# A change to a kernel

A Trainium2 kernel in raw Bass. Each change is traced through the code before it is run; then its result is given, and at the end why.

## The inputs

From the reference program:

~~~python
kernel_name = 'mk_flamingo_gated_d1_seqx_r4_2eb7bf'
~~~

The reference program's inputs, by name, type and shape:

~~~text
x: float32 [16, 256, 512]
ctx_2048: float32 [16, 256, 512]
g_xattn: float32 [1]
g_ffn: float32 [1]
L0_xattn_Wq: float32 [512, 2048]
L0_xattn_Wk: float32 [512, 2048]
L0_xattn_Wv: float32 [512, 2048]
L0_xattn_Wo: float32 [2048, 512]
L0_ffn_w_gate: float32 [2048, 512]
L0_ffn_w_up: float32 [2048, 512]
L0_ffn_w_down: float32 [512, 2048]
L0_ffn_ln_weight: float32 [2048]
~~~

## The kernel

This version passes the check below. Parts that the changes do not touch are left out, as marked.

~~~python
from contextlib import ExitStack
import numpy as np
import concourse.bass as bass
from concourse import mybir
F32 = mybir.dt.float32
F16 = mybir.dt.float16
BF16 = mybir.dt.bfloat16
I32 = mybir.dt.int32
U32 = mybir.dt.uint32
ALU = mybir.AluOpType
ACT = mybir.ActivationFunctionType
AX = mybir.AxisListType
ALL_MAX = bass.bass_isa.ReduceOp.max
ALL_ADD = bass.bass_isa.ReduceOp.add
P = 128
HI, LO = 0, 1
PAIRS = ((HI, HI), (HI, LO), (LO, HI))
LN_EPS, QUANT_EPS, RMS_EPS = 1e-5, 1e-5, 1e-6
QP = 127.0
MAGIC = 1.5 * 2.0 ** 23
EXP_BITS = 0x7F800000
TOP = 14
LN_SCALE = 2.0 ** 11
PROJ_SCALE = 2.0 ** -24
V_SCALE = 2.0 ** -19
# ... lines 26 to 32 stand in the diff
    NH = HD_ALL // HD
    NT = S // P
    KT = D // P
    Q = 4
# ... lines 37 to 53 stand in the diff
        xcT = sb("xcT", [P, 2, 2, 2, KT, S], F16)
        xraw = sb("xraw", [P, NT, D], F32)
        craw = sb("craw", [P, NT, D], F32)
        resid = sb("resid", [P, NT, D], F32)
        split = sb("split", [P, NT, 2, D], F16)
        QK = sb("QK", [P, 2, 2, 2 * S], F16)
        Pf = sb("Pf", [P, 2, NT, S], F32)
        Ps = sb("Ps", [P, 2, 2, NT, S], F16)
        PT = sb("PT", [P, 2, NT, S], F16)
        ident = sb("ident", [P, P], F16)
# ... lines 64 to 68 left out
        gsb = sb("gsb", [P, 2], F32)
        kqk = sb("kqk", [P, 2], F32)
        cmax = sb("cmax", [P, 4], F32)
        bscl = sb("bscl", [P, 8], F32)
# ... lines 73 to 81 left out
        ps = [ctx.enter_context(nc.psum_tensor(f"ps{i}", [P, 512], F32)) for i in range(8)]
        QKp, Sp, PTp, Op, MISC = ps[0:2], ps[2:4], ps[4], ps[5], ps[6:8]
        PTp16 = PTp[:, :].bitcast(F16)
        w_in = {n: [sem(f"w_in_{n}{c}") for c in range(4)] for n in "vkq"}
        wo_in = [sem(f"wo_in{slot}") for slot in range(2)]
        wpart_done, wsq_done, wtot_done = sem("wpart_done"), sem("wsq_done"), sem("wtot_done")
# ... lines 88 to 91 left out
        gate_in, gate_tanh, konst_a, konst_done = sem("gate_in"), sem("gate_tanh"), sem("konst_a"), sem("konst_done")
        ident_zero, ident_done, power_done = sem("ident_zero"), sem("ident_done"), sem("power_done")
        x_in, c_in, resid_in, x1_out = sem("x_in"), sem("c_in"), sem("resid_in"), sem("x1_out")
# ... lines 95 to 99 left out
        qk_done, qk_hi, qk_lo = sem("qk_done"), sem("qk_hi"), sem("qk_lo")
        v_done, v_hi, v_lo = sem("v_done"), sem("v_hi"), sem("v_lo")
        s_done, mx_done, nb_done, exp_done = sem("s_done"), sem("mx_done"), sem("nb_done"), sem("exp_done")
        ssc_done, rinv_done, p_hi, p_lo = sem("ssc_done"), sem("rinv_done"), sem("p_hi"), sem("p_lo")
        pt_done, pt_out, pv_done, o_hi, o_lo = (sem(n) for n in ("pt_done", "pt_out", "pv_done", "o_hi", "o_lo"))
        y_done, y_out = sem("y_done"), sem("y_out")
        dve_passed, pool_passed = sem("dve_passed"), sem("pool_passed")
# ... lines 107 to 109 left out
        x1_tiles = x1.rearrange("b (t p) d -> b p t d", p=P)
        w_dram = {n: w.rearrange("(t p) n -> p t n", p=P) for n, w in (("k", wk), ("q", wq), ("v", wv))}
        wo_dram = wo.rearrange("(h p) n -> p h n", p=P)
        ORDER = "vkqo"
        CHUNKS, CW = 4, KT * 512
# ... lines 115 to 126 left out
        def wait(e, s, v):
            if not isinstance(v, int) or v > 0:
                e.wait_ge(s, v)
# ... lines 130 to 150 left out
        NALL = NB * NH
# ... lines 152 to 156 left out
        def _(sp):
# ... lines 158 to 168 left out
            def store_x1(b):
                wait(sp, y_out, NT * (b + 1))
                sp.dma_start(x1_tiles[b], resid[:, :, :]).then_inc(x1_out, 16)
            def load_weight(n):
                for c in range(CHUNKS):
                    if n == "q":
                        sp.wait_ge(whi_done, c + 1)
                        sp.wait_ge(wlo_done, c + 1)
                    sp.dma_start(staged(n, c), w_dram[n][:, :, c * 512:(c + 1) * 512]).then_inc(w_in[n][c], 16)
            load_x(0)
            load_c(0)
            sp.dma_start(gsb[:, 0:1], gate.rearrange("(a n) -> a n", a=1).to_broadcast([P, 1])).then_inc(gate_in, 16)
# ... lines 181 to 183 left out
            for s in range(2 * CHUNKS):
                if 2 <= s < 6:
                    sp.wait_ge(wsq_done, CHUNKS + s - 1)
                elif s >= 6:
                    sp.wait_ge(wo_lo, s - 5)
                c = s % CHUNKS
                sp.dma_start(wo_slot(s).rearrange("p (h n) -> p h n", h=Q), wo_dram[:, c * Q:(c + 1) * Q, :]).then_inc(wo_in[s % 2], 16)
# ... lines 191 to 196 left out
            with sp.Fori(1, NB - 2) as b:
                load_x(b + 2)
                load_c(b + 2)
                store_x1(b - 1)
                load_resid(b)
# ... lines 202 to 212 stand in the diff
            nc.gpsimd.affine_select(out=ident[:, :], in_=ident[:, :], compare_op=ALU.not_equal, fill=1.0, base=0,
                                    pattern=[[-1, P]], channel_multiplier=1).then_inc(ident_done, 1)
            pool.wait_ge(power_done, 2)
# ... lines 216 to 219 left out
            def split_x_low(b):
                for t in range(NT):
                    wait(pool, split_hi, 2 * NT * b + t + 1)
                    nc.gpsimd.tensor_tensor(split[:, t, LO, :], xraw[:, t, :], split[:, t, HI, :], ALU.subtract).then_inc(split_lo, 1)
            def ctxt_max(b):
                wait(pool, cexp_done, b)
                wait_apart(pool, cmax_done, b + 1, pool_passed)
                nc.gpsimd.partition_all_reduce(cmax[:, 1:2], cmax[:, 0:1], P, ALL_MAX).then_inc(call_done, 1)
            def weight_bound(j):
                pool.wait_ge(wmax_done, j + 1)
                if ORDER[j] in "kq":
                    nc.gpsimd.partition_all_reduce(wall[:, j:j + 1], wmax[:, j:j + 1], P, ALL_MAX).then_inc(wall_done, 1)
                else:
                    nc.gpsimd.partition_all_reduce(wmax[:, j:j + 1], wmax[:, j:j + 1], P, ALL_ADD).then_inc(wtot_done, 1)
                    pool.wait_ge(wtot_done, j // 3 + 1)
                    nc.gpsimd.tensor_tensor(wall[:, j:j + 1], wmax[:, j:j + 1], power[:, 1:2], ALU.pow).then_inc(wall_done, 1)
            def wo_low(c):
                pool.wait_ge(wo_hi, c + 1)
                nc.gpsimd.tensor_tensor(wo_split(LO, c), wo_slot(c), wo_split(HI, c), ALU.subtract).then_inc(wo_lo, 1)
# ... lines 239 to 253 left out
            wo_low(2)
            x_rstd(2)
            wo_low(3)
# ... lines 257 to 262 stand in the diff
                for t in range(NT):
                    wait(act, xn_done, NT * b + t + 1)
                    wait(act, turned, 2 * NT * b - NT + t + 1)
                    nc.scalar.activation(split[:, t, HI, :], xraw[:, t, :], ACT.Copy).then_inc(split_hi, 1)
            def split_c(b):
                for t in range(NT):
                    wait(act, cscl_done, b + 1)
                    wait(act, turned, 2 * NT * b + t + 1)
                    nc.scalar.activation(split[:, t, HI, :], craw[:, t, :], ACT.Copy, scale=cmax[:, 3:4]).then_inc(split_hi, 1)
            def v_unit(u, group):
                for t in range(NT):
                    wait(act, v_done, NT * u + t + 1)
                    nc.scalar.activation(V[:, HI, t, bass.ds(group * 512, 512)], MISC[t][:, :], ACT.Copy,
                                         scale=V_SCALE).then_inc(v_hi, 1)
            def weight_squares(j, c, junk, junk_free):
                n = ORDER[j]
# ... lines 279 to 285 left out
                nc.scalar.activation(junk, src, ACT.Square, accum_out=wpart[:, j, c:c + 1]).then_inc(wsq_done, 1)
            def split_weight(j, c):
                act.wait_ge(wscl_done, j + 1)
                if j == 2:
                    act.wait_ge(wlo_done, 2 * CHUNKS)
                nc.scalar.activation(split_of(ORDER[j], HI, c), staged(ORDER[j], c), ACT.Copy, scale=wscl[:, j:j + 1]).then_inc(whi_done, 1)
# ... lines 292 to 319 left out
            def softmax(n, i):
                wait(act, nb_done, n + 1)
                wait(act, p_lo, n - 1)
                for t in range(NT):
                    last = nc.scalar.activation(Pf[:, i % 2, t, :], Sp[i % 2][:, t * S:(t + 1) * S], ACT.Exp,
                                                bias=nb_[:, i % 2, t:t + 1], scale=bscl[:, 0:1],
                                                accum_out=ssum[:, i % 2, t:t + 1])
# ... lines 327 to 335 left out
            def o_high(n, h):
                wait(act, pv_done, n + 1)
                nc.scalar.activation(OT[:, bass.ds(h, 1), HI, :].rearrange("p a q -> p (a q)"), Op[:, 0:S], ACT.Copy,
                                     scale=1.0 / PROB_SCALE).then_inc(o_hi, 1)
            def head_step(n, b, k, i, first_quad, with_v):
                live = lambda lag: not first_quad or i >= lag
                quad0 = isinstance(k, int)
                last_batch = isinstance(b, int) and b == NB - 1
                if i > 0:
                    qk_high(n - 1, i - 1)
                if live(4):
                    if i == 0 and not quad0:
                        wait(act, y_done, NT * b)
                        if isinstance(b, int) and b == 0:
                            act.wait_ge(wo_lo, CHUNKS)
# ... lines 351 to 355 left out
                if quad0 and i == 3 and not last_batch:
# ... lines 357 to 359 left out
                if i == 3:
                    qk_high(n, i)
                    if with_v:
                        v_unit(b * NQ + k + 3, 3 if quad0 else k - 1)
                if first_quad and i == 1:
                    split_wo(0)
                    split_wo(1)
                if first_quad and i == 2:
# ... lines 368 to 373 stand in the diff
                    o_high(n - 4, NH - 4 + lag)
                    if lag < 2:
                        softmax(n - 2, n % 2)
# ... lines 377 to 382 stand in the diff
                wait(dve, x_in, 16 * (b + 1))
                for t in range(NT):
                    nc.vector.bn_stats(bn[:, t, :], xraw[:, t, :]).then_inc(bn_done, 1)
                for t in range(NT):
                    wait_apart(dve, bn_done, NT * b + t + 1, dve_passed)
# ... lines 388 to 391 left out
            def norm_x(b):
# ... lines 393 to 395 left out
                for t in range(NT):
                    wait(dve, rs_done, NT * b + t + 1)
                    nc.vector.tensor_scalar(xraw[:, t, :], xraw[:, t, :], mv[:, t, 0:1], rstd[:, t, 1:2],
                                            ALU.subtract, ALU.mult).then_inc(xn_done, 1)
            def power_of_two(src, clipped, exp2, scl, sems, count, floor=TINY):
                all_done, clip_done, e_done, s_done_ = sems
                wait(dve, all_done, count)
                nc.vector.tensor_scalar_max(clipped, src, floor).then_inc(clip_done, 1)
                wait(dve, clip_done, count)
                nc.vector.tensor_scalar(exp2.bitcast(I32), clipped.bitcast(I32), EXP_BITS, None, ALU.bitwise_and).then_inc(e_done, 1)
                wait(dve, e_done, count)
                nc.vector.tensor_scalar(scl.bitcast(I32), exp2.bitcast(I32), -1.0, float((254 + TOP) << 23),
                                        ALU.mult, ALU.add).then_inc(s_done_, 1)
            def ctxt_max(b):
                wait(dve, c_in, 16 * (b + 1))
                nc.vector.tensor_reduce(cmax[:, 0:1], craw[:, :, :], AX.XY, ALU.max, apply_absolute_value=True).then_inc(cmax_done, 1)
# ... lines 412 to 441 left out
            def weight_max(j, c):
                n = ORDER[j]
                dve.wait_ge(w_in[n][c], 16)
                nc.vector.tensor_reduce(wpart[:, j, c:c + 1], w_f32[STAGE[n]][:, c * CW:(c + 1) * CW], AX.X, ALU.max,
                                        apply_absolute_value=True).then_inc(wpart_done, 1)
            def weight_scale(j):
                by_max = ORDER[j] in "kq"
                if by_max:
                    dve.wait_ge(wpart_done, j * CHUNKS)
                else:
                    dve.wait_ge(wsq_done, (j // 3 + 1) * CHUNKS)
                nc.vector.tensor_reduce(wmax[:, j:j + 1], wpart[:, j, :], AX.X, ALU.max if by_max else ALU.add).then_inc(wmax_done, 1)
                power_of_two(wall[:, j:j + 1], bscl[:, 7:8], wexp[:, j:j + 1], wscl[:, j:j + 1],
                             (wall_done, wclip_done, wexp_done, wscl_done), j + 1, TINY if by_max else NORM_FLOOR)
# ... lines 456 to 493 left out
            def row_max(n, i):
                wait(dve, s_done, n + 1)
                nc.vector.tensor_reduce(mx[:, i % 2, :], Sp[i % 2][:, :].rearrange("p (t k) -> p t k", t=NT), AX.X, ALU.max).then_inc(mx_done, 1)
                wait(dve, mx_done, n + 1)
                nc.vector.tensor_scalar(nb_[:, i % 2, :], mx[:, i % 2, :], bscl[:, 1:2], None, ALU.mult).then_inc(nb_done, 1)
            def probabilities(n, i):
# ... lines 500 to 502 left out
                nc.vector.reciprocal(rinv[:, i % 2, :], ssc[:, i % 2, :]).then_inc(rinv_done, 1)
                wait(dve, rinv_done, n + 1)
                wait(dve, pt_done, n - 1)
                for t in range(NT):
                    last = nc.vector.tensor_scalar(Ps[:, i % 2, HI, t, :], Pf[:, i % 2, t, :], rinv[:, i % 2, t:t + 1], None, ALU.mult)
                last.then_inc(p_hi, 1)
                wait(dve, p_hi, n + 1)
                for t in range(NT):
                    last = nc.vector.scalar_tensor_tensor(Ps[:, i % 2, LO, t, :], Pf[:, i % 2, t, :], rinv[:, i % 2, t:t + 1],
                                                          Ps[:, i % 2, HI, t, :], ALU.mult, ALU.subtract)
                last.then_inc(p_lo, 1)
            def qk_low(n, i):
                wait(dve, qk_hi, n + 1)
                nc.vector.scalar_tensor_tensor(QK[:, i % 2, LO, :], QKp[i % 2][:, :], PROJ_SCALE, QK[:, i % 2, HI, :],
                                               ALU.mult, ALU.subtract).then_inc(qk_lo, 1)
            def o_low(n, h):
# ... lines 519 to 530 stand in the diff
                second = not (isinstance(b, int) and b >= NB - 2)
                last_batch = isinstance(b, int) and b == NB - 1
                if i > 0:
                    qk_low(n - 1, i - 1)
# ... lines 535 to 538 left out
                if live(1):
                    if quad0 and i == 1:
# ... lines 541 to 543 left out
                if first_quad:
                    if i == 0:
                        weight_scale(3)
# ... lines 547 to 559 left out
                if quad0 and i == 3:
# ... lines 561 to 572 left out
                    wait(dve, y_out, NT * b)
                    nc.vector.tensor_copy(bscl[:, 2:3], bscl[:, 5:6]).then_inc(oscl_done, 1)
                    if not last_batch:
# ... lines 576 to 578 left out
                if i == 3:
                    qk_low(n, i)
                    if with_v:
                        v_low(b * NQ + k + 3, 3 if quad0 else k - 1)
            def finish():
                for lag in range(LAG + 1):
                    n = NALL + lag
                    o_low(n - 4, NH - 4 + lag)
                    if lag < 2:
# ... lines 588 to 595 stand in the diff
                wait(pe, split_lo, 2 * NT * b + which * NT + t + 1)
                wait(pe, split_hi, 2 * NT * b + which * NT + t + 1)
                wait(pe, tenant[0], tenant[1] + t + 1)
                out = MISC[t][:, :].bitcast(F16)
                for part in (HI, LO):
                    for kt in range(KT):
                        last = nc.tensor.transpose(out[:, (part * KT + kt) * P:(part * KT + kt + 1) * P],
                                                   split[:, t, part, kt * P:(kt + 1) * P], ident[:, :])
                last.then_inc(turned, 1)
            def project(n, b, h, i, side):
                w = w_view["qk"[side]]
                par = b % 2
                for kt in range(KT):
# ... lines 609 to 615 left out
            def v_tiles(u, b, group, tenant):
                par = b % 2
                for t in range(NT):
# ... lines 619 to 626 left out
                    last.then_inc(v_done, 1)
# ... lines 628 to 652 left out
            def output(b, tenant):
                pe.wait_ge(wo_lo, CHUNKS)
                wait(pe, o_lo, NH * (b + 1))
                for t in range(NT):
                    wait(pe, tenant[0], tenant[1] + t + 1)
                    for h in range(NH):
                        for po, pw in PAIRS:
                            last = nc.tensor.matmul(MISC[t][:, :], OT[:, h, po, t * P:(t + 1) * P], wo_view[:, pw, h, :],
                                                    start=(h == 0 and (po, pw) == PAIRS[0]), stop=(h == NH - 1 and (po, pw) == PAIRS[-1]))
                    last.then_inc(y_done, 1)
# ... lines 663 to 670 left out
            def head_step(n, b, k, i, first_quad, with_v):
                live = lambda lag: not first_quad or i >= lag
                quad0 = isinstance(k, int)
                last_batch = isinstance(b, int) and b == NB - 1
# ... lines 675 to 685 left out
                if quad0 and i == 3:
# ... lines 687 to 691 left out
                    project(n, b, h, i, 1).then_inc(qk_done, 1)
                    if not last_batch:
                        turn(b + 1, 1, 1, tenant)
                else:
                    project(n, b, h, i, 1).then_inc(qk_done, 1)
                if live(3):
                    values(n - 3, back(k, i, 3))
                if quad0 and i == 1 and not last_batch:
                    for t in range(NT):
                        turn(b + 1, 0, t, (v_lo, NT * (b * NQ + 2)))
                if i == 3 and with_v:
                    u = b * NQ + k + 3
                    if quad0:
                        v_tiles(u, b, 3, tenant if last_batch else (turned_out, 2 * NT * (b + 1) + NT))
# ... lines 706 to 708 left out
            def finish():
                for lag in range(LAG):
                    n = NALL + lag
                    turn_probs(n - 3, (n - 3) % 2)
                    if lag < 1:
                        scores(n - 1, (n - 1) % 2)
# ... lines 715 to 723 stand in the diff
    NC = I // CH
    GROUP = 8
    XS = 6
    assert (KD, NC, KI) == (4, 4, 16) and TILES % 2 == 0
    with ExitStack() as ctx:
        def sb(name, shape, dt):
# ... lines 730 to 741 stand in the diff
        xq = sb("xq", [P, 2, D], BF16)
# ... lines 743 to 768 stand in the diff
        x_turned, xT_done = sem("x_turned"), sem("xT_done")
        g_done, u_done, silu_done, h_done, sq_done, z_done = (sem(n) for n in ("g_done", "u_done", "silu_done", "h_done", "sq_done", "z_done"))
# ... lines 771 to 778 stand in the diff
        def wait_apart(e, s, v, passed):
            wait(e, s, v)
            e.sem_inc(passed, 1)
        def wait(e, s, v):
            if not isinstance(v, int) or v > 0:
                e.wait_ge(s, v)
# ... lines 785 to 796 left out
        def weight_dst(j, g):
            if j < 2:
                return (wgT, wuT)[j][:, :, g * 2 * P:(g + 1) * 2 * P]
            return wdT[:, 2 * g:2 * g + 2, :]
# ... lines 801 to 803 left out
        def _(sp):
            def load(t):
                wait(sp, stored, 16 * (t - XS + 1))
                sp.dma_start(x1t[:, bass.ds(t % XS, 1), :].rearrange("p a d -> p (a d)"), x1_tiles[bass.ds(t, 1)].rearrange("a p d -> p (a d)")).then_inc(x1_in, 16)
# ... lines 808 to 822 stand in the diff
            with sp.Fori(TILES - XS, TILES) as t:
                store(t)
            sp.wait_ge(stored, 16 * TILES)
        @block.gpsimd
        def _(pool):
            nc.gpsimd.memset(ident[:, :], 0.0).then_inc(ident_zero, 1)
            nc.gpsimd.memset(cst[:, 0:1], MAGIC).then_inc(cst_done, 1)
            nc.gpsimd.memset(cst[:, 1:2], -0.5).then_inc(cst_done, 1)
            nc.gpsimd.memset(cst[:, 2:3], LN_EPS).then_inc(cst_done, 1)
            pool.wait_ge(ident_zero, 1)
# ... lines 833 to 841 stand in the diff
                wait(pool, xs_done["veps"], t + 1)
                nc.gpsimd.tensor_tensor(xst[:, i, 8:9], xst[:, i, 15:16], cst[:, 1:2], ALU.pow).then_inc(xs_done["rstd"], 1)
            def round_x(t, i):
                wait_apart(pool, xs_done["scale"], t + 1, pool_passed)
                nc.gpsimd.tensor_scalar(xc[:, i, :], xc[:, i, :], xst[:, i, 12:13], MAGIC, ALU.mult, ALU.add).then_inc(xs_done["round"], 1)
                wait(pool, x_turned, t - 1)
                wait_apart(pool, xs_done["round"], t + 1, pool_passed)
                nc.gpsimd.tensor_scalar(xq[:, i, :], xc[:, i, :], -MAGIC, None, ALU.add).then_inc(xs_done["int"], 1)
            def hidden_rstd(t, i):
                wait(pool, hs_done["veps"], t + 1)
                nc.gpsimd.tensor_tensor(hst[:, i, 10:11], hst[:, i, 9:10], cst[:, 1:2], ALU.pow).then_inc(hs_done["rstd"], 1)
            def weighted(t, i, c):
# ... lines 854 to 857 left out
                nc.gpsimd.tensor_tensor(z[:, i, c * CH:(c + 1) * CH], hf[:, c % 2, :], lnw[:, c * CH:(c + 1) * CH], ALU.mult).then_inc(z_done, 1)
            def step(t, i, has=(1, 1, 1, 1, 1)):
# ... lines 860 to 866 left out
                if now:
                    weighted(t, i, 1)
                    weighted(t, i, 2)
# ... lines 870 to 881 stand in the diff
        def _(act):
# ... lines 883 to 901 stand in the diff
            def square(t, i, c):
                n = NC * t + c
                wait(act, h_done, n + 1)
# ... lines 905 to 907 left out
                nc.scalar.activation(junk[:, c % 2, :], hf[:, c % 2, :], ACT.Square, accum_out=hst[:, i, 4 + c:5 + c]).then_inc(sq_done, 1)
            def hT_copy(t):
                wait(act, y_done, t)
# ... lines 911 to 916 left out
            def silu(t, i, c):
# ... lines 918 to 920 left out
                if c == 0:
                    wait(act, xs_done["dq"], 2 * t + 2)
                nc.scalar.activation(sg[:, c % 2, :], Gp[c % 2][:, :], ACT.Silu, scale=xdq[:, i, 0:1]).then_inc(silu_done, 1)
# ... lines 924 to 941 left out
                    silu(t, i, 3)
                    square(t, i, 2)
            xT_copy(0, 0)
# ... lines 945 to 973 stand in the diff
                    nc.vector.tensor_copy(weight_dst(j, g), weight_src(g)).then_inc(wturned_dve, 1)
            def x_stats(t, i):
                S_ = xs_done
                col = lambda a: xst[:, i, a:a + 1]
                slot = x1t[:, bass.ds(t % XS, 1), :].rearrange("p a d -> p (a d)")
                wait(dve, x1_in, 16 * (t + 1))
                nc.vector.bn_stats(xst[:, i, 0:6], slot).then_inc(S_["bn"], 1)
            def x_centre(t, i):
                S_ = xs_done
                col = lambda a: xst[:, i, a:a + 1]
                slot = x1t[:, bass.ds(t % XS, 1), :].rearrange("p a d -> p (a d)")
                wait_apart(dve, S_["bn"], t + 1, dve_passed)
                nc.vector.bn_aggr(xst[:, i, 6:8], xst[:, i, 0:6]).then_inc(S_["mv"], 1)
                wait(dve, S_["mv"], t + 1)
                nc.vector.tensor_scalar(xc[:, i, :], slot, col(6), None, ALU.subtract).then_inc(S_["centred"], 1)
            def x_max(t, i):
                S_ = xs_done
                col = lambda a: xst[:, i, a:a + 1]
                wait(dve, S_["centred"], t + 1)
                nc.vector.tensor_reduce(col(9), xc[:, i, :], AX.X, ALU.max, apply_absolute_value=True).then_inc(S_["max"], 1)
            def x_scale(t, i):
                S_ = xs_done
                col = lambda a: xst[:, i, a:a + 1]
                wait(dve, S_["max"], t + 1)
                wait(dve, S_["rstd"], t + 1)
                nc.vector.tensor_scalar(col(10), col(9), col(8), QUANT_EPS, ALU.mult, ALU.max).then_inc(S_["clip"], 1)
                wait(dve, S_["clip"], t + 1)
                nc.vector.reciprocal(col(11), col(10)).then_inc(S_["inv"], 1)
                wait(dve, S_["inv"], t + 1)
                nc.vector.tensor_scalar(col(12), col(11), col(8), QP, ALU.mult, ALU.mult).then_inc(S_["scale"], 1)
            def x_dequant(t, i):
                wait(dve, silu_done, NC * (t - 1))
                wait(dve, xs_done["clip"], t + 1)
                for j in range(2):
                    nc.vector.tensor_scalar(xdq[:, i, j:j + 1], xst[:, i, 10:11], wst[:, j, 4:5], None, ALU.mult).then_inc(xs_done["dq"], 1)
            def hidden(t, i, c):
# ... lines 1010 to 1014 left out
                nc.vector.scalar_tensor_tensor(hf[:, c % 2, :], Up[c % 2][:, :], xdq[:, i, 1:2], sg[:, c % 2, :],
                                               ALU.mult, ALU.mult).then_inc(h_done, 1)
            def z_max(t, i, c):
                wait(dve, z_done, NC * t + c + 1)
                nc.vector.tensor_reduce(hst[:, i, c:c + 1], z[:, i, c * CH:(c + 1) * CH], AX.X, ALU.max, apply_absolute_value=True).then_inc(hs_done["max"], 1)
            def h_sum(t, i):
                S_ = hs_done
                col = lambda a: hst[:, i, a:a + 1]
                wait(dve, sq_done, NC * (t + 1))
                nc.vector.tensor_reduce(col(8), hst[:, i, 4:8], AX.X, ALU.add).then_inc(S_["sum"], 1)
                wait(dve, S_["sum"], t + 1)
                nc.vector.tensor_scalar(col(9), col(8), 1.0 / I, RMS_EPS, ALU.mult, ALU.add).then_inc(S_["veps"], 1)
            def h_max(t, i):
                S_ = hs_done
                wait(dve, S_["max"], NC * (t + 1))
                nc.vector.tensor_reduce(hst[:, i, 11:12], hst[:, i, 0:4], AX.X, ALU.max).then_inc(S_["allmax"], 1)
            def h_scale(t, i):
                S_ = hs_done
                col = lambda a: hst[:, i, a:a + 1]
                wait(dve, S_["allmax"], t + 1)
                wait(dve, S_["rstd"], t + 1)
# ... lines 1036 to 1042 stand in the diff
                wait(dve, hs_done["round"], t + 1)
                wait(dve, h_turned, 2 * (t - 1))
                for half in range(2):
                    cols = slice(half * I // 2, (half + 1) * I // 2)
                    nc.vector.tensor_scalar(hq[:, i, cols], z[:, i, cols], -MAGIC, None, ALU.add).then_inc(hs_done["int"], 1)
            def result(t, i):
                slot = x1t[:, bass.ds(t % XS, 1), :].rearrange("p a d -> p (a d)")
                wait(dve, y_done, t + 1)
                nc.vector.scalar_tensor_tensor(slot, Yp[:, :], hst[:, i, 15:16], slot, ALU.mult, ALU.add).then_inc(y_out, 1)
            def step(t, i, has=(1, 1, 1, 1, 1)):
# ... lines 1053 to 1081 left out
                if now:
                    hidden(t, i, 3)
                if last:
# ... lines 1085 to 1115 stand in the diff
                        pe.wait_ge(wturned_act if g % 2 else wturned_dve, (n - 4) // 2 + 1)
                    dst = ps[g % 4][:, :].bitcast(BF16)
                    for a in range(4):
                        for two in range(2):
                            if j < 2:
                                src, at = t_view[:, 2 * g + two, a * P:(a + 1) * P], a * 2 + two
                            else:
                                src, at = t_view[:, a, (2 * g + two) * P:(2 * g + two + 1) * P], two * 4 + a
                            last = nc.tensor.transpose(dst[:, at * P:(at + 1) * P], src, ident[:, :])
                    last.then_inc(wturned, 1)
            def turn_x(t, i):
                wait(pe, xs_done["int"], t + 1)
                wait(pe, xT_done, t)
                for k in range(KD):
# ... lines 1130 to 1148 left out
            def down(t):
                wait(pe, y_out, t)
# ... lines 1151 to 1153 left out
                last.then_inc(y_done, 1)
            turn_x(0, 0)
            pe.wait_ge(wturned_dve, 3 * GROUP // 2)
            pe.wait_ge(wturned_act, 3 * GROUP // 2)
# ... lines 1158 to 1170 left out
                if now:
                    gate_up(t, i, 3)
            run(pe, step)
# ... lines 1174 to 1181 stand in the diff
    import concourse.bacc as bacc
    from concourse.bass_utils import run_bass_kernel_spmd
    nc = bacc.Bacc("TRN2", target_bir_lowering=False, num_devices=1)
    arrays, args = {}, []
    for name in INPUTS:
        a = np.ascontiguousarray(inputs[name])
        arrays[f"in_{name}_dram"] = a
        args.append(nc.dram_tensor(f"in_{name}_dram", a.shape, mybir.dt.from_np(a.dtype), kind="ExternalInput").ap())
    out = nc.dram_tensor("out_0_dram", inputs["x"].shape, F32, kind="ExternalOutput").ap()
# ... lines 1191 to 1193 left out
~~~

## The check

Each version is built for the chip and then run in the instruction-level simulator with its race detector on. The run must end, and the outputs must be finite and agree with the reference within bounds. A version can fail by a data race, a semaphore race, a deadlock, NaN or inf, wrong values, a read of memory that it has not written, or a refusal by the build. The simulator fills memory that was never written with NaN and refuses most reads of bytes that still belong to an earlier tile.

## Change 1, to the kernel above

~~~diff
--- before.py
+++ after.py
@@ -26,7 +26,36 @@
 PROB_SCALE = 2.0 ** 14
 TINY = 1e-30
 NORM_FLOOR = 2.0 ** -50
-def attention(nc, x, ctxt, gate, wq, wk, wv, wo, x1):
+class Shared:
+    DOWN, UP, GATE = 2, 1, 0
+    ORDER = (DOWN, UP, GATE)
+    CHUNKS = 4
+    def __init__(self, nc, ctx, w_gate, w_up, w_down):
+        def sb(name, shape, dt):
+            return ctx.enter_context(nc.sbuf_tensor(name, shape, dt))
+        def sem(name):
+            return ctx.enter_context(nc.semaphore(name))
+        I, D = w_gate.shape
+        self.count = I * D
+        self.width = I * D // P
+        self.cw = self.width // self.CHUNKS
+        self.r = {n: sb(f"w_{n}", [P, 2, self.width], F16) for n in "kqvo"}
+        self.VO = sb("VO", [P, 2, self.width], F16)
+        full = lambda n: self.r[n][:, :, :].rearrange("p a n -> p (a n)").bitcast(F32)
+        self.nat = [full("v"), full("k"), full("q")]
+        self.tern = [self.VO[:, 0, :].bitcast(BF16), self.r["v"][:, 0, :].bitcast(BF16), self.r["v"][:, 1, :].bitcast(BF16)]
+        self.w_dram = [w.rearrange("(t p) n -> p t n", p=P) for w in (w_gate, w_up, w_down)]
+        self.magic = sb("magic", [P, 1], F32)
+        self.wabs = sb("wabs", [P, 3, self.CHUNKS], F32)
+        self.wst = sb("wst", [P, 3, 5], F32)
+        self.magic_done = sem("magic_done")
+        self.chunk_in = [sem(f"chunk_in{c}") for c in range(self.CHUNKS)]
+        self.abs_done = sem("abs_done")
+        self.nat_in = [None, sem("nat_in1"), sem("nat_in2")]
+        self.wpart_done, self.wtot_done, self.wmean_done, self.winv_done, self.wdq_done = (sem(n) for n in (
+            "fw_part", "fw_tot", "fw_mean", "fw_inv", "fw_dq"))
+        self.wround_done, self.wlow_done, self.tern_done = sem("wround_done"), sem("wlow_done"), sem("tern_done")
+def attention(nc, sh, x, ctxt, gate, wq, wk, wv, wo, x1):
     NB, S, D = x.shape
     HD_ALL = wq.shape[1]
     HD = P
@@ -37,17 +66,17 @@
     NQ = NH // Q
     LAG = 3
     SCALE = 1.0 / float(np.sqrt(HD))
-    assert (NT, KT, NQ, LAG) == (2, 4, 4, 3) and S == 256 and D == 512
+    assert (NT, KT, NQ, LAG) == (2, 4, 4, 3) and S == 256 and D == 512 and sh.width == KT * HD_ALL == 2 * NT * HD_ALL
     with ExitStack() as ctx:
         def sb(name, shape, dt):
             return ctx.enter_context(nc.sbuf_tensor(name, shape, dt))
         def sem(name):
             return ctx.enter_context(nc.semaphore(name))
-        w_sb = {n: sb(f"w_{n}", [P, 2, KT * HD_ALL], F16) for n in "kqvo"}
+        w_sb = sh.r
         w_view = {n: w_sb[n][:, :, :].rearrange("p a (t n) -> p a t n", t=KT) for n in "kqv"}
         wo_view = w_sb["o"][:, :, :].rearrange("p a (h n) -> p a h n", h=NH)
         w_f32 = {n: w_sb[n][:, :, :].rearrange("p a n -> p (a n)").bitcast(F32) for n in "kqvo"}
-        VO = sb("VO", [P, 2, 2 * NT * HD_ALL], F16)
+        VO = sh.VO
         V = VO[:, 0, :].rearrange("p (a t n) -> p a t n", a=2, t=NT)
         OT = VO[:, 1, :].rearrange("p (h a q) -> p h a q", h=NH, a=2)
         OT_f32 = VO[:, 1, :].bitcast(F32)
@@ -202,11 +231,23 @@
             for b in (NB - 2, NB - 1):
                 store_x1(b - 1)
                 load_resid(b)
+            sp.wait_ge(v_done, NT * NB * NQ)
+            for m in range(3 * sh.CHUNKS):
+                j, c = sh.ORDER[m // sh.CHUNKS], m % sh.CHUNKS
+                if m >= sh.CHUNKS:
+                    sp.wait_ge(sh.abs_done, m - sh.CHUNKS + 1)
+                rows = sh.w_dram[j].shape[1] // sh.CHUNKS
+                sp.dma_start(sh.nat[0][:, c * sh.cw:(c + 1) * sh.cw].rearrange("p (t n) -> p t n", t=rows),
+                             sh.w_dram[j][:, c * rows:(c + 1) * rows, :]).then_inc(sh.chunk_in[c], 16)
+            sp.wait_ge(qk_done, NALL)
+            for j in (sh.UP, sh.DOWN):
+                sp.dma_start(sh.nat[j].rearrange("p (t n) -> p t n", t=sh.w_dram[j].shape[1]), sh.w_dram[j]).then_inc(sh.nat_in[j], 16)
             store_x1(NB - 1)
             sp.wait_ge(x1_out, 16 * NB)
         @block.gpsimd
         def _(pool):
             nc.gpsimd.memset(ident[:, :], 0.0).then_inc(ident_zero, 1)
+            nc.gpsimd.memset(sh.magic[:, :], MAGIC).then_inc(sh.magic_done, 1)
             nc.gpsimd.memset(power[:, 0:1], -0.5).then_inc(power_done, 1)
             nc.gpsimd.memset(power[:, 1:2], 0.5).then_inc(power_done, 1)
             pool.wait_ge(ident_zero, 1)
@@ -257,6 +298,9 @@
             with pool.Fori(1, NB - 2) as b:
                 for_next(b, True)
             for_next(NB - 2, False)
+            for j in range(3):
+                pool.wait_ge(sh.wpart_done, j + 1)
+                nc.gpsimd.partition_all_reduce(sh.wst[:, j, 1:2], sh.wst[:, j, 0:1], P, ALL_ADD).then_inc(sh.wtot_done, 1)
         @block.scalar
         def _(act):
             def split_x(b):
@@ -368,6 +412,18 @@
                     split_wo(2)
                 if quad0 and i == 0 and not last_batch:
                     split_x(b + 1)
+                if last_batch and not quad0:
+                    sum_abs(k, i)
+            def sum_abs(k, i):
+                wait(act, sh.chunk_in[i], 16 * k)
+                wait(act, sh.abs_done, (k - 1) * sh.CHUNKS + i)
+                nc.scalar.activation(xraw[:, :, :].rearrange("p t d -> p (t d)").bitcast(BF16), sh.nat[0][:, i * sh.cw:(i + 1) * sh.cw],
+                                     ACT.Abs, accum_out=sh.wabs[:, bass.ds(k - 1, 1), i]).then_inc(sh.abs_done, 1)
+            def weight_round(j):
+                act.wait_ge(sh.winv_done, j + 1)
+                if sh.nat_in[j]:
+                    act.wait_ge(sh.nat_in[j], 16)
+                nc.scalar.activation(sh.nat[j], sh.nat[j], ACT.Identity, bias=sh.magic[:, :], scale=sh.wst[:, j, 3:4]).then_inc(sh.wround_done, 1)
             def finish():
                 for lag in range(LAG + 1):
                     n = NALL + lag
@@ -377,6 +433,9 @@
                     if lag < 3:
                         pt_copy(n - 3)
             run(act, head_step, finish)
+            act.wait_ge(sh.magic_done, 1)
+            for j in range(3):
+                weight_round(j)
         @block.vector
         def _(dve):
             def x_stats(b):
@@ -519,12 +578,14 @@
                 wait(dve, o_hi, n + 1)
                 at = lambda part: OT[:, bass.ds(h, 1), part, :].rearrange("p a q -> p (a q)")
                 nc.vector.scalar_tensor_tensor(at(LO), Op[:, 0:S], 1.0 / PROB_SCALE, at(HI), ALU.mult, ALU.subtract).then_inc(o_lo, 1)
+            def output_tile(b, t):
+                wait(dve, resid_in, 16 * (b + 1))
+                wait(dve, y_done, NT * b + t + 1)
+                nc.vector.scalar_tensor_tensor(resid[:, t, :], MISC[t][:, :], bscl[:, 2:3], resid[:, t, :],
+                                               ALU.mult, ALU.add).then_inc(y_out, 1)
             def output(b):
-                wait(dve, resid_in, 16 * (b + 1))
-                for t in range(NT):
-                    wait(dve, y_done, NT * b + t + 1)
-                    nc.vector.scalar_tensor_tensor(resid[:, t, :], MISC[t][:, :], bscl[:, 2:3], resid[:, t, :],
-                                                   ALU.mult, ALU.add).then_inc(y_out, 1)
+                for t in range(NT):
+                    output_tile(b, t)
             def head_step(n, b, k, i, first_quad, with_v):
                 live = lambda lag: not first_quad or i >= lag
                 quad0 = isinstance(k, int)
@@ -588,8 +649,30 @@
                         probabilities(n - 2, n % 2)
                     if lag < 1:
                         row_max(n - 1, (n - 1) % 2)
-                output(NB - 1)
+            def weight_scale_ffn(j):
+                wst = sh.wst
+                nc.vector.tensor_reduce(wst[:, j, 0:1], sh.wabs[:, sh.ORDER.index(j), :], AX.X, ALU.add).then_inc(sh.wpart_done, 1)
+                dve.wait_ge(sh.wtot_done, j + 1)
+                nc.vector.tensor_scalar(wst[:, j, 2:3], wst[:, j, 1:2], 1.0 / sh.count, QUANT_EPS, ALU.mult, ALU.max).then_inc(sh.wmean_done, 1)
+                dve.wait_ge(sh.wmean_done, j + 1)
+                nc.vector.reciprocal(wst[:, j, 3:4], wst[:, j, 2:3]).then_inc(sh.winv_done, 1)
+                nc.vector.tensor_scalar_mul(wst[:, j, 4:5], wst[:, j, 2:3], 1.0 / QP).then_inc(sh.wdq_done, 1)
+            def weight_ternary(j):
+                dve.wait_ge(sh.wround_done, j + 1)
+                if j == sh.GATE:
+                    dve.wait_ge(pv_done, NALL)
+                nc.vector.tensor_scalar(sh.tern[j], sh.nat[j], MAGIC, 1.0, ALU.subtract, ALU.min).then_inc(sh.wlow_done, 1)
+                dve.wait_ge(sh.wlow_done, j + 1)
+                nc.vector.tensor_scalar_max(sh.tern[j], sh.tern[j], -1.0).then_inc(sh.tern_done, 1)
             run(dve, head_step, finish)
+            dve.wait_ge(sh.abs_done, 3 * sh.CHUNKS)
+            for j in range(3):
+                weight_scale_ffn(j)
+            weight_ternary(sh.GATE)
+            output_tile(NB - 1, 0)
+            weight_ternary(sh.UP)
+            output_tile(NB - 1, 1)
+            weight_ternary(sh.DOWN)
         @block.tensor
         def _(pe):
             def turn(b, which, t, tenant):
@@ -715,9 +798,9 @@
                     values(n - 3, NH - 3 + lag)
                 output(NB - 1, (v_lo, NT * (NB * NQ - 1)))
             run(pe, head_step, finish)
-def feed_forward(nc, x1, gate, w_gate, w_up, w_down, ln_weight, out):
+def feed_forward(nc, sh, x1, gate, ln_weight, out):
     T, D = x1.shape
-    I = w_gate.shape[0]
+    I = ln_weight.shape[0]
     KD, KI = D // P, I // P
     TILES = T // P
     CH = 512
@@ -730,12 +813,9 @@
             return ctx.enter_context(nc.sbuf_tensor(name, shape, dt))
         def sem(name):
             return ctx.enter_context(nc.semaphore(name))
-        wT = [sb("wgT", [P, KD * I], BF16), sb("wuT", [P, KD * I], BF16), sb("wdT", [P, KI * D], BF16)]
-        wgT = wT[0][:, :].rearrange("p (k n) -> p k n", k=KD)
-        wuT = wT[1][:, :].rearrange("p (k n) -> p k n", k=KD)
-        wdT = wT[2][:, :].rearrange("p (k n) -> p k n", k=KI)
-        nat = sb("nat", [P, 2, KD * I], F32)
-        tern = sb("tern", [P, KD * I], BF16)
+        wgT = sh.r["o"][:, 0, :].bitcast(BF16).rearrange("p (k n) -> p k n", k=KD)
+        wuT = sh.r["o"][:, 1, :].bitcast(BF16).rearrange("p (k n) -> p k n", k=KD)
+        wdT = sh.VO[:, 1, :].bitcast(BF16).rearrange("p (k n) -> p k n", k=KI)
         lnw = sb("lnw", [P, I], F32)
         x1t = sb("x1t", [P, XS, D], F32)
         xc = sb("xc", [P, 2, D], F32)
@@ -743,26 +823,23 @@
         xT = sb("xT", [P, 2, KD, P], BF16)
         sg = sb("sg", [P, 2, CH], F32)
         hf = sb("hf", [P, 2, CH], F32)
-        z = sb("z", [P, 2, I], F32)
+        z = sh.r["k"][:, 0, :].bitcast(F32).rearrange("p (b n) -> p b n", b=2)
         junk = sb("junk", [P, 2, CH], BF16)
-        hq = sb("hq", [P, 2, I], BF16)
+        hq = sh.r["q"][:, 0, 0:2 * I].bitcast(BF16).rearrange("p (b n) -> p b n", b=2)
         hT = sb("hT", [P, KI, P], BF16)
         ident = sb("identb", [P, P], BF16)
         cst = sb("cst", [P, 3], F32)
         xdq = sb("xdq", [P, 2, 2], F32)
         gsb = sb("gsb2", [P, 2], F32)
-        wsum = sb("wsum", [P, 3, KI], F32)
-        wst = sb("wst", [P, 3, 5], F32)
+        wst = sh.wst
+        ydq = sb("ydq", [P, 1], F32)
         xst = sb("xst", [P, 2, 16], F32)
         hst = sb("hst", [P, 2, 24], F32)
         ps = [ctx.enter_context(nc.psum_tensor(f"fps{i}", [P, 512], F32)) for i in range(8)]
         Gp, Up, HTp, Yp, XTp = ps[0:2], ps[2:4], ps[4:6], ps[6], ps[7]
-        nat_in = [sem(f"nat_in{j}") for j in range(3)]
+        ydq_done = sem("ydq_done")
         lnw_in, gate_in, gate_tanh = sem("lnw_in"), sem("gate2_in"), sem("gate2_tanh")
         ident_zero, ident_done, cst_done = sem("identb_zero"), sem("identb_done"), sem("cst_done")
-        wsum_done, wpart_done, wtot_done, wmean_done, winv_done, wdq_done = (sem(n) for n in (
-            "wsum_done", "wpart_done", "wtot_done", "wmean_done", "winv_done", "wdq_done"))
-        wround_done, wlow_done, tern_done = sem("wround_done"), sem("wlow_done"), sem("tern_done")
         wturned, wturned_dve, wturned_act = sem("wturned"), sem("wturned_dve"), sem("wturned_act")
         x1_in, dve_passed, pool_passed = sem("x1_in"), sem("dve_passed2"), sem("pool_passed2")
         xs_done = {n: sem(f"x_{n}") for n in ("bn", "mv", "veps", "rstd", "centred", "max", "clip", "inv", "scale", "dq", "round", "int")}
@@ -771,8 +848,6 @@
         hs_done = {n: sem(f"h_{n}") for n in ("max", "sum", "veps", "rstd", "allmax", "clip", "inv", "scale", "dq", "round", "int")}
         h_turned, hT_done, y_done, y_out, stored = (sem(n) for n in ("h_turned", "hT_done", "fy_done", "fy_out", "stored"))
         block = ctx.enter_context(nc.Block())
-        w_dram = [w_gate.rearrange("(t p) n -> p t n", p=P), w_up.rearrange("(t p) n -> p t n", p=P),
-                  w_down.rearrange("(t p) n -> p t n", p=P)]
         NROW = [KI, KI, KD]
         x1_tiles = x1.rearrange("(t p) d -> t p d", p=P)
         out_tiles = out.rearrange("(t p) d -> t p d", p=P)
@@ -808,15 +883,10 @@
             def store(t):
                 wait(sp, y_out, t + 1)
                 sp.dma_start(out_tiles[bass.ds(t, 1)].rearrange("a p d -> p (a d)"), x1t[:, bass.ds(t % XS, 1), :].rearrange("p a d -> p (a d)")).then_inc(stored, 16)
-            for j in range(3):
-                if j == 2:
-                    sp.wait_ge(wlow_done, 1)
-                sp.dma_start(nat[:, j % 2, :].rearrange("p (t n) -> p t n", t=NROW[j]), w_dram[j]).then_inc(nat_in[j], 16)
-                if j == 0:
-                    sp.dma_start(gsb[:, 0:1], gate.rearrange("(a n) -> a n", a=1).to_broadcast([P, 1])).then_inc(gate_in, 16)
-                    sp.dma_start(lnw[:, :], ln_weight.rearrange("(a n) -> a n", a=1).to_broadcast([P, I])).then_inc(lnw_in, 16)
-                    for t in range(XS):
-                        load(t)
+            for t in range(XS):
+                load(t)
+            sp.dma_start(gsb[:, 0:1], gate.rearrange("(a n) -> a n", a=1).to_broadcast([P, 1])).then_inc(gate_in, 16)
+            sp.dma_start(lnw[:, :], ln_weight.rearrange("(a n) -> a n", a=1).to_broadcast([P, I])).then_inc(lnw_in, 16)
             with sp.Fori(XS, TILES) as t:
                 store(t - XS)
                 load(t)
@@ -833,9 +903,6 @@
             nc.gpsimd.affine_select(out=ident[:, :], in_=ident[:, :], compare_op=ALU.not_equal, fill=1.0, base=0,
                                     pattern=[[-1, P]], channel_multiplier=1).then_inc(ident_done, 1)
             pool.wait_ge(cst_done, 3)
-            def weight_sum(j):
-                pool.wait_ge(wpart_done, j + 1)
-                nc.gpsimd.partition_all_reduce(wst[:, j, 1:2], wst[:, j, 0:1], P, ALL_ADD).then_inc(wtot_done, 1)
             def quant_x(t, i):
                 wait(pool, xs_done["mv"], t + 1)
                 nc.gpsimd.tensor_tensor(xst[:, i, 15:16], xst[:, i, 7:8], cst[:, 2:3], ALU.add).then_inc(xs_done["veps"], 1)
@@ -870,12 +937,9 @@
                     weighted(t, i, 3)
                 if x2:
                     round_x(t + 2, i)
-            weight_sum(0)
-            weight_sum(1)
             for t in range(2):
                 quant_x(t, t)
                 round_x(t, t)
-            weight_sum(2)
             pool.wait_ge(lnw_in, 16)
             run(pool, step)
         @block.scalar
@@ -883,19 +947,12 @@
             act.wait_ge(gate_in, 16)
             nc.scalar.activation(gsb[:, 1:2], gsb[:, 0:1], ACT.Tanh).then_inc(gate_tanh, 1)
             act.wait_ge(cst_done, 3)
-            def weight_round(j):
-                act.wait_ge(winv_done, j + 1)
-                nc.scalar.activation(nat[:, j % 2, :], nat[:, j % 2, :], ACT.Identity, bias=cst[:, 0:1], scale=wst[:, j, 3:4]).then_inc(wround_done, 1)
             def weight_out(j):
                 for g in range(1, GROUP, 2):
                     act.wait_ge(wturned, GROUP * j + g + 1)
                     nc.scalar.activation(weight_dst(j, g), weight_src(g), ACT.Copy).then_inc(wturned_act, 1)
-            weight_round(0)
-            weight_round(1)
-            weight_out(0)
-            weight_round(2)
-            weight_out(1)
-            weight_out(2)
+            for j in range(3):
+                weight_out(j)
             def hidden_round(t, i):
                 wait(act, hs_done["scale"], t + 1)
                 nc.scalar.activation(z[:, i, :], z[:, i, :], ACT.Identity, bias=cst[:, 0:1], scale=hst[:, i, 14:15]).then_inc(hs_done["round"], 1)
@@ -945,29 +1002,6 @@
             run(act, step)
         @block.vector
         def _(dve):
-            def weight_stats(j):
-                dve.wait_ge(nat_in[j], 16)
-                nc.vector.tensor_reduce(wsum[:, j, :], nat[:, j % 2, :].rearrange("p (a n) -> p a n", a=KI), AX.X, ALU.add,
-                                        apply_absolute_value=True).then_inc(wsum_done, 1)
-                dve.wait_ge(wsum_done, j + 1)
-                nc.vector.tensor_reduce(wst[:, j, 0:1], wsum[:, j, :], AX.X, ALU.add).then_inc(wpart_done, 1)
-            def weight_scale(j):
-                dve.wait_ge(wtot_done, j + 1)
-                nc.vector.tensor_scalar(wst[:, j, 2:3], wst[:, j, 1:2], 1.0 / (I * D), QUANT_EPS, ALU.mult, ALU.max).then_inc(wmean_done, 1)
-                dve.wait_ge(wmean_done, j + 1)
-                nc.vector.reciprocal(wst[:, j, 3:4], wst[:, j, 2:3]).then_inc(winv_done, 1)
-                if j == 2:
-                    dve.wait_ge(gate_tanh, 1)
-                    nc.vector.tensor_scalar(wst[:, j, 4:5], wst[:, j, 2:3], gsb[:, 1:2], 1.0 / QP, ALU.mult, ALU.mult).then_inc(wdq_done, 1)
-                else:
-                    nc.vector.tensor_scalar_mul(wst[:, j, 4:5], wst[:, j, 2:3], 1.0 / QP).then_inc(wdq_done, 1)
-            def weight_ternary(j):
-                dve.wait_ge(wround_done, j + 1)
-                if j:
-                    dve.wait_ge(wturned, GROUP * j)
-                nc.vector.tensor_scalar(tern[:, :], nat[:, j % 2, :], MAGIC, 1.0, ALU.subtract, ALU.min).then_inc(wlow_done, 1)
-                dve.wait_ge(wlow_done, j + 1)
-                nc.vector.tensor_scalar_max(tern[:, :], tern[:, :], -1.0).then_inc(tern_done, 1)
             def weight_out(j):
                 for g in range(0, GROUP, 2):
                     dve.wait_ge(wturned, GROUP * j + g + 1)
@@ -1036,7 +1070,7 @@
                 nc.vector.tensor_scalar(col(12), col(11), col(10), QUANT_EPS, ALU.mult, ALU.max).then_inc(S_["clip"], 1)
                 wait(dve, S_["clip"], t + 1)
                 nc.vector.reciprocal(col(13), col(12)).then_inc(S_["inv"], 1)
-                nc.vector.tensor_scalar(col(15), col(12), wst[:, 2, 4:5], None, ALU.mult).then_inc(S_["dq"], 1)
+                nc.vector.tensor_scalar(col(15), col(12), ydq[:, :], None, ALU.mult).then_inc(S_["dq"], 1)
                 wait(dve, S_["inv"], t + 1)
                 nc.vector.tensor_scalar(col(14), col(13), col(10), QP, ALU.mult, ALU.mult).then_inc(S_["scale"], 1)
             def hidden_int(t, i):
@@ -1085,31 +1119,25 @@
                     hidden_int(t - 1, 1 - i)
                 if now:
                     z_max(t, i, 2)
-            for j in range(2):
-                weight_stats(j)
-                weight_scale(j)
-            weight_ternary(0)
-            dve.wait_ge(wdq_done, 2)
             for t in range(2):
                 x_stats(t, t)
                 x_centre(t, t)
+            weight_out(0)
+            for t in range(2):
                 x_max(t, t)
                 x_scale(t, t)
             x_dequant(0, 0)
-            weight_out(0)
-            weight_ternary(1)
-            weight_stats(2)
-            weight_scale(2)
+            dve.wait_ge(gate_tanh, 1)
+            nc.vector.tensor_scalar(ydq[:, :], wst[:, 2, 4:5], gsb[:, 1:2], None, ALU.mult).then_inc(ydq_done, 1)
             weight_out(1)
-            weight_ternary(2)
             weight_out(2)
+            dve.wait_ge(ydq_done, 1)
             run(dve, step)
         @block.tensor
         def _(pe):
             pe.wait_ge(ident_done, 1)
             for j in range(3):
-                pe.wait_ge(tern_done, j + 1)
-                t_view = tern[:, :].rearrange("p (t n) -> p t n", t=NROW[j])
+                t_view = sh.tern[j].rearrange("p (t n) -> p t n", t=NROW[j])
                 for g in range(GROUP):
                     n = GROUP * j + g
                     if n >= 4:
@@ -1174,8 +1202,10 @@
 def program(nc, x, ctxt, g_xattn, g_ffn, wq, wk, wv, wo, w_gate, w_up, w_down, ln_weight, out):
     NB, S, D = x.shape
     x1 = nc.dram_tensor("x1", (NB, S, D), F32, kind="Internal").ap()
-    attention(nc, x, ctxt, g_xattn, wq, wk, wv, wo, x1)
-    feed_forward(nc, x1.rearrange("b s d -> (b s) d"), g_ffn, w_gate, w_up, w_down, ln_weight, out.rearrange("b s d -> (b s) d"))
+    with ExitStack() as ctx:
+        sh = Shared(nc, ctx, w_gate, w_up, w_down)
+        attention(nc, sh, x, ctxt, g_xattn, wq, wk, wv, wo, x1)
+        feed_forward(nc, sh, x1.rearrange("b s d -> (b s) d"), g_ffn, ln_weight, out.rearrange("b s d -> (b s) d"))
 INPUTS = ["x", "ctx_2048", "g_xattn", "g_ffn", "L0_xattn_Wq", "L0_xattn_Wk", "L0_xattn_Wv", "L0_xattn_Wo",
           "L0_ffn_w_gate", "L0_ffn_w_up", "L0_ffn_w_down", "L0_ffn_ln_weight"]
 def kernel(**inputs):
~~~

### Trace

1. Hunks in order.
- `Shared`: `r` ("kqvo"), `VO`, views `nat` and `tern`, small `magic`, `wabs`, `wst`, 16 semaphores.
- `attention`: `w_sb` and `VO` come from `sh`.
- SP: 12 chunk loads into `nat[0]`, then loads into `nat[1]`, `nat[2]`, then `store_x1(NB - 1)`.
- Pool: `magic` memset, three all-reduces.
- ACT: `sum_abs` in the last batch, with `xraw` as junk; `weight_round` after `finish`.
- DVE: `output_tile` split out; `weight_scale_ffn` and `weight_ternary` after `finish`.
- `feed_forward`: `wgT`, `wuT`, `wdT`, `z`, `hq` become views; own weight loads, statistics and the `tern_done`/`wdq_done` waits go; `ydq` added; DVE start reordered.
- `program`: `sh` spans both phases.

2. Shapes. D=512, KT=4, NH=16, HD_ALL=2048, so `KT * HD_ALL` is 8192. The new assert makes I*D/128 = 8192, so I=2048 and `cw`=2048. Each `r` is 2*8192 F16, 32 KiB, and `nat` is 8192 F32. Gate and up have 16 row tiles, `rows`=4, 4*512=2048. Down has 4 row tiles of 2048, `rows`=1, 2048. Both match a chunk. Junk `xraw` is 2*512 F32, or 2048 BF16, equal to the chunk. `z` takes 8192 F16 = 4096 F32 = 2*2048; `hq` takes 4096 elements = 2*2048; `wdT` is 16*512=8192. All fit.

3. Space in attention. 4*32768 + 32768 = 163840; `xcT` 8192*2 = 16384; `xraw`, `craw`, `resid`, `split`, `QK`, `Pf`, `Ps` 7*4096 = 28672; `PT` 2048; `ident` 256. The sum is 211200 bytes against about 208 KiB. The visible small tensors are 8+8+16+32. New bytes are 4+48+60=112. The remaining small tensors are left out, so the total is not closed exactly, but about 1600 bytes minus 112 leaves room for per-partition scalars. In the second phase: 163840 + 8192 + 12288 + 4096 + 2048 + 2048 + 4096 + 4096 + 2048 + 4096 + 256 = 207104, with small ones beside it. That fits.

4. May the first chunk overwrite `r["v"]`? SP has `sp.wait_ge(v_done, NT * NB * NQ)`. Units go up to `b * NQ + k + 3`; in the last batch, k=0, that is unit NB*NQ-1, whose two tiles bring v_done to exactly that count. No PE read of wv follows. The wait is met at quad 0, before ACT calls `sum_abs` at k=1, so there is no cycle.

5. Chunk reuse. m=0..3 issue freely. m=4 waits abs_done 1, which the k=1, i=0 read gives; m=7 waits 4; m=11 waits 8, given by k=2, i=3. ACT waits `sh.chunk_in[i], 16 * k`: 16, 32, 48. A chunk's second DMA is issued only after ACT observed the first full 16, so the increments of two transfers never mix on one semaphore, the danger that the Trainium skill's DMA page, "DMA: Bandwidth & Descriptors", warns of. The abs count reaches 12, which DVE waits for.

6. Is `xraw` still live when it becomes junk? Its last rows are x of batch NB-1. ACT's split reads are its own earlier work, and `turned` covers their results. Pool's `split_x_low` reads end in split_lo, which PE's `turn` waits for before the projections of the last batch; ACT's `qk_high` then waits for those. DVE wrote before `xn_done`. No `load_x` follows. Between two junk writes ACT waits `(k - 1) * sh.CHUNKS + i`: 0, 1, ..., 11, exactly the previous writes. Closed.

7. Order of the weights. `ORDER` is down, up, gate, so `wabs` rows 0, 1, 2 hold them, and `ORDER.index(j)` maps gate to row 2. The last data in `nat[0]` is gate, which is what `weight_round(0)` needs. The loads into k and q follow `sp.wait_ge(qk_done, NALL)`, after all projection reads. `weight_round(1)` and `(2)` wait for separate `nat_in`.

8. Scalars. DVE's reduce increments wpart_done; Pool waits for it; DVE waits wtot_done, then wmean_done before the reciprocal; ACT waits winv_done and magic_done. Each has one incrementing engine. The accumulator output is F32 `[P,1]`: `bass.ds(k - 1, 1), i` leaves one element. The tables page "ScalarE: Activation LUTs" says abs is in every set.

9. Ternary aliases. `tern[0]` lies on V; `dve.wait_ge(pv_done, NALL)` covers PE's reads. `tern[1]` and `tern[2]` lie on the halves of `nat[0]`. Gate's read of `nat[0]` completes at wlow_done 1, which DVE waits for before writing either. OT is untouched until the next phase.

10. Could the end of attention deadlock? ACT's rounds wait on DVE scales, which wait on Pool and abs_done 12, already complete. DVE's `output_tile` waits y_done, which needs o_lo from DVE's `finish`, issued earlier, and resid already loaded. SP's final store waits both tiles; the up and down loads are issued ahead of it. PE's output needs none of the ternary work. The order runs through.

11. Phase boundary. `pe.wait_ge(tern_done, j + 1)` is gone, and nothing waits for tern_done 3 or wdq_done. The final `nc.vector.tensor_scalar_max(sh.tern[j], ...)` is DVE's last instruction, and PE transposes it in the next Block. DVE's queue is not PE's queue, and PE's first transposes, of `sh.tern[0]`, have no wait on DVE in that Block, so their order rests on the Block exit. The skill says dispatch is not completion, while a drain is. The exit's code is not printed. The two phases already reuse SBUF, PSUM and DRAM across this boundary, though most of those accesses had semaphore chains of their own. This remains a risk.

12. Second phase start. DVE does stats and centre for t=0,1, then `weight_out(0)`, which needs only PE's wturned; PE needs ident and the copies of ACT and DVE. ACT waits gate_in and cst_done, both unconditional. Pool's `round_x(0)` waits scale, which comes after `weight_out(0)`; PE does not wait for Pool until `turn_x`. No cycle. PE's tern buffers are separate, so no write-after-read remains.

13. `ydq` = mean/QP times tanh, after gate_tanh; `dve.wait_ge(ydq_done, 1)` precedes `run`. The factor equals the old column 4. `wgT`/`wuT` overwrite wo, whose PE reads ended at y_done; `wdT` overwrites OT, likewise. `z` and `hq` overwrite `nat[1]` and `nat[2]`, read by DVE in the earlier block.

14. Weighing. No fault is certain in the printed lines. The riskiest access is PE's read of `sh.tern[0]` without tern_done, across the boundary between the Blocks; the riskiest one inside a block, the junk write to `xraw`, is closed by split_lo before the last projections. The forecast is a pass, with a data race at the boundary as the main alternative.

Verdict before the run: it passes the check (chance of passing: 77 in 100).

### Result

The version failed with a semaphore race.

~~~text
SemaphoreRace: DVE (I-7923) waits for semaphore $205 x1_in >= 16, which can be met by SP (I-7253) (incremented it to 16) and also by SP (I-7258) (incremented it to 96): on hardware the wait may pass after either.
~~~

## Trying a fix

DVE's wait `x1_in >= 16` is `x_stats(0, 0)`. SP's I-7253 raises the count to 16 and I-7258 to 96 = 16 * XS: the first and sixth of the six `load(t)` calls issued with nothing between them. Their increments come from several DMA engines, so later loads' increments can supply part of the 16 before tile 0 has landed. Previously DVE first passed `weight_stats(1)`, hence `nat_in[1]`, whose load SP issued behind all six; the strongly ordered increments described by the Trainium skill's DMA page covered them. The change deleted that `weight_stats` and moved `x_stats` to DVE's start. DVE must again know all six loads complete. One wait for 16 * XS supplies that; a semaphore per slot would not fit the run-time `t`.

~~~diff
--- before.py
+++ after.py
@@ -1120,4 +1120,5 @@
                 if now:
                     z_max(t, i, 2)
+            dve.wait_ge(x1_in, 16 * XS)
             for t in range(2):
                 x_stats(t, t)
~~~

Count 96 needs all six loads, so no subset can meet the new wait. Load 6 waits for `stored`, hence for DVE's own later `y_out`, and cannot contribute early. SP issues the six loads unconditionally, so no cycle arises, and no memory is added. The later smaller waits then find their increments already ordered, as before the change. The remaining risk is a hidden fault further on, such as PE's ternary read across the Block boundary. Chance of passing: 83 in 100.

The patched version passed the check.

The pass confirms that one wait for 96 before `x_stats(0, 0)` closes the race; the patched version was not run on a chip. It is a cure with more order than needed: tile 0's statistics wait for tile 5 too, as they did before the change through the `nat` load 1. "DVE must again know all six loads complete" is too strong: it would also do for SP to issue each of the six loads only after the one before it had landed.

## Why change 1 failed

The deciding rule: where loads in flight share one semaphore, a count below their total does not tell which of them landed, unless the increments not counted are ordered after the wait or after the counted ones. The DMA page therefore advises one semaphore per in-flight slot. What protected these lines before was the wait for `nat` load 1; both kinds of load cover 128 partitions, so by that page's rule for the number of engines all 16 took part in each. A chip could be harmed: the page reports stale partitions in this pattern (this kernel not run).

The trace in hindsight. Step 12 rightly says "DVE does stats and centre for t=0,1, then `weight_out(0)`", but it never tested the `x1_in` wait inside `x_stats` against the six loads. Its sentence "PE does not wait for Pool until `turn_x`" is false, though harmless: PE first waits for `ident_done`, which Pool gives. Step 5 had applied the needed rule, that increments of two transfers must not mix below a wait that counts only one of them, but only to `chunk_in`.

Step 14's "No fault is certain in the printed lines" was therefore false, and it ranked the Block boundary as the main risk instead.

The printed kernel and diff showed enough to ask. Step 1 listed the weight loads and statistics as gone, but no step asked which other data their waits had covered.

Step 11's worry, PE reading `sh.tern` without `tern_done`, remains unchanged in the patched version, so the check accepts the Block boundary; whether a chip does is not run. The byte sums of step 3 and the chunk counts of step 5 recount correctly.

To carry over. When a change deletes or moves a wait for a load, check whether that completion also covered earlier DMAs that share one semaphore, and test each remaining intermediate wait value against every transfer then in flight whose increment is ordered neither after the wait nor after the increments that the wait counts.
